# A change to a kernel

A Trainium2 kernel in raw Bass. Each change is traced through the code before it is run; then its result is given, and at the end why.

## The inputs

From the reference program:

~~~python
kernel_name = 'mk_flamingo_gated_d2_seqx_r8_8acec3'
~~~

The reference program's inputs, by name, type and shape:

~~~text
x: float32 [64, 64, 128]
ctx_1024: float32 [64, 64, 128]
mask_BxSxS2_ik1: int32 [64, 64, 64]
g_xattn: float32 [2]
g_ffn: float32 [2]
L0_xattn_Wq_w: float32 [128, 128]
L0_xattn_Wq_b: float32 [128]
L0_xattn_Wk_w: float32 [128, 128]
L0_xattn_Wk_b: float32 [128]
L0_xattn_Wv_w: float32 [128, 128]
L0_xattn_Wv_b: float32 [128]
L0_xattn_Wo_w: float32 [128, 128]
L0_xattn_Wo_b: float32 [128]
L0_ffn_w_gate: float32 [352, 128]
L0_ffn_w_up: float32 [352, 128]
L0_ffn_w_down: float32 [128, 352]
L1_xattn_Wq: float32 [128, 128]
L1_xattn_bq: float32 [128]
L1_xattn_Wk: float32 [128, 128]
L1_xattn_bk: float32 [128]
L1_xattn_Wv: float32 [128, 128]
L1_xattn_bv: float32 [128]
L1_ffn_Wq: float32 [128, 128]
L1_ffn_bq: float32 [128]
L1_ffn_Wk: float32 [128, 128]
L1_ffn_bk: float32 [128]
L1_ffn_Wv: float32 [128, 128]
L1_ffn_bv: float32 [128]
L1_ffn_Wo: float32 [128, 128]
L1_ffn_bo: float32 [128]
L1_ffn_gW: float32 [128, 8]
L1_ffn_gb: float32 [8]
L1_ffn_W1: float32 [8, 128, 256]
L1_ffn_b1: float32 [8, 256]
L1_ffn_W2: float32 [8, 256, 128]
L1_ffn_b2: float32 [8, 128]
L1_ffn_ln1_g: float32 [128]
L1_ffn_ln1_b: float32 [128]
L1_ffn_ln2_g: float32 [128]
L1_ffn_ln2_b: float32 [128]
~~~

## The kernel

This version passes the check below. Parts that the changes do not touch are left out, as marked.

~~~python
import concourse.bass as bass
from concourse import mybir
from contextlib import ExitStack
F32 = mybir.dt.float32
I32 = mybir.dt.int32
ALU = mybir.AluOpType
ACT = mybir.ActivationFunctionType
AX = mybir.AxisListType
def rep(ap, axis, n):
    ap = ap.unsqueeze(axis)
    shape = list(ap.shape)
    shape[axis] = n
    return ap.to_broadcast(shape)
def flamingo_gated_stack(nc, x, ctx_in, mask, g_xattn, g_ffn,
                         wq0, bq0, wk0, bk0, wv0, bv0, wo0, bo0, w_gate, w_up, w_down,
                         wq1, bq1, wk1, bk1, wv1, bv1,
                         fwq, fbq, fwk, fbk, fwv, fbv, fwo, fbo, gw, gb, w1, b1, w2, b2,
                         ln1_g, ln1_b, ln2_g, ln2_b, out):
    NB, S, D = x.shape
    P = 128
    T = 4
    TB = 2 * T
    N = T * P
    GROUPS = NB * S // N
    HD = 8
    HEADS = D // HD
    PAIRS = HEADS // 2
    Q4 = 4
    I = w_gate.shape[0]
    IC = [(0, 128), (128, 128), (256, I - 256)]
    BLK = 16
    E = gw.shape[1]
    FCH = w1.shape[2] // P
    VX = 2 * HD + 1
    EPS = 1e-5
    MAGIC = 1.5 * 2.0 ** 22
    def tiles(ap):
        return ap.rearrange("b s d -> (b s) d").rearrange("(t p) d -> p t d", p=P)
    x_v, c_v, m_v, o_v = tiles(x), tiles(ctx_in), tiles(mask), tiles(out)
    ctx = ExitStack()
    with ctx:
        def sb(name, shape, dt=F32):
            return ctx.enter_context(nc.sbuf_tensor(name, [P] + shape, dt))
        signals = []
        def signal(name):
            signals.append(ctx.enter_context(nc.semaphore(name)))
            return signals[-1]
# ... lines 48 to 65 left out
        WW = 6 * P + I
        wraw = sb("wraw", [WW])
        wqd = wraw
        WBL = WW // BLK
# ... lines 70 to 77 left out
        NSS = 2 * T * HEADS
# ... lines 79 to 83 left out
        QB = T * I // BLK
        NBL = max(WBL, QB)
        amax = sb("amax", [NBL]); scl = sb("scl", [NBL]); rcp = sb("rcp", [NBL])
        WID = max(T * I, WW)
        qa = sb("qa", [WID]); qm = sb("qm", [WID])
# ... lines 89 to 113 left out
        Ra = ctx.enter_context(nc.psum_tensor("Ra", [P, 2 * 512], F32))
        Ga = ctx.enter_context(nc.psum_tensor("Ga", [P, 512], F32))
        Rb = ctx.enter_context(nc.psum_tensor("Rb", [P, 2 * 512], F32))
        Gb = ctx.enter_context(nc.psum_tensor("Gb", [P, 512], F32))
        H = ctx.enter_context(nc.psum_tensor("H", [P, 512], F32))
        Y = ctx.enter_context(nc.psum_tensor("Y", [P, 512], F32))
        Ra0, Ra1, Rb0, Rb1 = Ra[:, 0:512], Ra[:, 512:1024], Rb[:, 0:512], Rb[:, 512:1024]
        ld_0 = ctx.enter_context(nc.semaphore("ld_0"))
        ld_f = ctx.enter_context(nc.semaphore("ld_f"))
        ld_1 = ctx.enter_context(nc.semaphore("ld_1"))
        setup = ctx.enter_context(nc.semaphore("setup"))
        vset = ctx.enter_context(nc.semaphore("vset"))
        w0prep = ctx.enter_context(nc.semaphore("w0prep"))
        wprep = ctx.enter_context(nc.semaphore("wprep"))
# ... lines 128 to 140 left out
        def turn(first=False, layer0=True, layer1=True, experts=True, ahead=None, mask_of=None, behind=None):
            block = nc.Block()
            block.__enter__()
            def run(engine, stages):
                parts = "a" * layer0 + "b" * layer1 + "e" * experts
                for name in ORDER[parts][engine].split():
                    stages[name]()
            @block.sync
            def _(sp):
                def load_xc(g):
                    sp.dma_start(xin[:], x_v[:, bass.ds(g * T, T), :]).then_inc(ld_x, 16)
                    sp.dma_start(cin[:], c_v[:, bass.ds(g * T, T), :]).then_inc(ld_c, 16)
                def row(v):
                    n = v.shape[0]
                    return v.rearrange("(a n) -> a n", a=1).to_broadcast([P, n])
                def col(v):
                    return v.rearrange("(n a) -> n a", a=1)
# ... lines 158 to 199 left out
            def _(pl):
# ... lines 201 to 212 left out
                def norm_rsqrt(sig, m, r):
                    pl.wait_ge(sig, 2)
                    pl.tensor_scalar(r[:, 1], m[:, :, 0], -1.0, None, ALU.mult)
                    pl.tensor_scalar(r[:, 0], m[:, :, 1], EPS, None, ALU.add).then_inc(sig, 1)
                    pl.wait_ge(sig, 3)
                    pl.tensor_tensor(r[:, 0], r[:, 0], mhalf[:], ALU.pow).then_inc(sig, 1)
                    pl.wait_ge(sig, 4)
                    pl.tensor_tensor(r[:, 1], r[:, 1], r[:, 0], ALU.mult).then_inc(sig, 1)
                def a_n1():
                    norm_rsqrt(n1, mv0, rstd0)
                    if first:
# ... lines 224 to 229 left out
                        pl.wait_ge(ld_x, 16)
                    pl.tensor_tensor(xr[:], xin[:], rep(rows[:, 3, :], 1, T), ALU.add).then_inc(s_xb0, 1)
                def a_n2():
                    norm_rsqrt(n2, mv0, rstd0)
                def a_hand():
                    pl.wait_ge(s_ctx, 2)
                    if layer1:
                        pl.wait_ge(s_kv1, 1)
                    pl.tensor_scalar(cTh[:], cT[:], 1.0, None, ALU.mult).then_inc(s_hand, 1)
                def b_n3():
                    norm_rsqrt(n3, mv1, rstd1)
                def b_n4():
                    norm_rsqrt(n4, mv1, rstd1)
                def b_srcb():
                    pl.wait_ge(n4, 6)
                    pl.tensor_tensor(srcb[:], src[:], rep(rows[:, 6, :], 1, T), ALU.add).then_inc(s_sb, 1)
                def b_n5():
                    norm_rsqrt(n5, mv1, rstd1)
                    pl.wait_ge(n5, 6)
                    pl.tensor_tensor(y4[:], y4[:], rep(rows[:, 7, :], 1, T), ALU.mult).then_inc(n5, 1)
                    pl.wait_ge(n5, 7)
                    if experts:
                        pl.wait_ge(s_y0, 2)
                    pl.tensor_tensor(xm[:], y4[:], rep(rows[:, 8, :], 1, T), ALU.add).then_inc(n5, 1)
                def b_xb():
                    if experts:
                        pl.wait_ge(n6, 8)
                    pl.wait_ge(s_a1, 13)
                    pl.tensor_tensor(xb[:], xs[:], rep(rows[:, 10, :], 1, T), ALU.add).then_inc(s_xb, 1)
                def e_end():
                    norm_rsqrt(n6, mv6, rstd6)
                    pl.wait_ge(n6, 6)
                    pl.tensor_tensor(zn[:], zn[:], rep(rows[:, 9, :], 1, T), ALU.mult).then_inc(n6, 1)
# ... lines 263 to 265 left out
            def _(act):
                if first:
                    act.wait_ge(ld_0, 16 * LOADS_0)
                    act.activation(tg[:], gates[:], ACT.Tanh).then_inc(w0prep, 1)
                    act.wait_ge(w0prep, 2)
                    act.activation(w0T[:], Ra0.rearrange("p (w n) -> p w n", w=4), ACT.Copy).then_inc(w0prep, 1)
                def copy(dst, source, sig, step, f=ACT.Copy, **kw):
                    act.wait_ge(sig, step)
                    act.activation(dst, source, f, **kw).then_inc(sig, 1)
                def norm(sig, source, dst, r):
                    act.wait_ge(sig, 5)
                    for t in range(T):
                        last = act.activation(dst[:, t, :], source[:, t, :], ACT.Identity,
                                              scale=r[:, 0, t:t + 1], bias=r[:, 1, t:t + 1])
                    last.then_inc(sig, 1)
                def by_head(dst, source, bias):
                    for j in range(Q4):
                        last = act.activation(dst[:, :, j, :], source.rearrange("p (b s) -> p b s", s=S), ACT.Identity,
                                              scale=headmask[:, j:j + 1], bias=bias(j))
                    return last
                def a_n1x(): norm(n1, xin, xn0, rstd0)
                def a_n2x(): norm(n2, xr, xn0, rstd0)
                def b_n3x(): norm(n3, xh, xn1, rstd1)
                def b_n4x(): norm(n4, xs, src, rstd1)
                def b_n5x(): norm(n5, y4, y4, rstd1)
                def e_endx(): norm(n6, acc, zn, rstd6)
                def a_ctx(): copy(cT[:], Ga[:], s_ctx, 1)
                def a_n1t(): copy(xT0[:], Ga[:], n1, 7)
                def a_qkv(): copy(qk2[:], qk[:], s_qk0, 2, ACT.Square)
                def a_qkt():
                    act.wait_ge(s_qk0, 19)
                    act.activation(kT0[:], Ra0, ACT.Copy).then_inc(s_qk0, 1)
                    by_head(hT0, Ga[:], lambda j: 0.0).then_inc(s_qk0, 1)
                def a_s0(t):
                    copy(A0[:, t % 2, :], Ra[:], s_s0, 2 * t + 1, ACT.Square)
                def a_half(half):
                    act.wait_ge(s_o0, 2 * half + 1)
                    act.activation(o0[0:S, 2 * half:2 * half + 2].rearrange("p t b n -> p (t b n)"), Ga[0:S, :], ACT.Copy)\
                        .then_inc(s_o0, 1)
                def a_o0t(): copy(oT0[:], Ga[:], s_o0, 5)
                def a_wprep():
                    if first:
                        act.wait_ge(wprep, 11)
                        act.activation(wguT[:], Ra[:].rearrange("p (w c) -> p w c", w=2)[:, :, 0:I], ACT.Copy)
                        act.activation(wdT[:, 0:2, :], Ga[:, 0:256].rearrange("p (c n) -> p c n", c=2), ACT.Copy)
                        act.activation(wdT[0:I - 256, 2, :], Ga[0:I - 256, 256:384], ACT.Copy).then_inc(wprep, 1)
                def a_qxt(): copy(xT0[:], Ga[:], s_f, 1)
                def a_gu(t): copy(th[:], Ra[:, 0:I], s_f, 3 + 4 * t, ACT.Tanh, scale=0.5)
                def a_qht():
                    act.wait_ge(s_d, 1)
                    act.activation(hqT[:, 0:2, :], Ra[:].rearrange("p (c n) -> p c n", c=2), ACT.Copy)
                    act.activation(hqT[0:I - 256, 2, :], Ga[0:I - 256, :], ACT.Copy).then_inc(s_d, 1)
                def b_kv1(): copy(k1T[:], Rb1, s_kv1, 1, ACT.Identity, bias=cols[:, 1:2])
                def b_n3t(): copy(xT1[:], Gb[:], n3, 7)
                def b_q1(): copy(q1T[:], Gb[:], s_q1, 1, ACT.Identity, bias=cols[:, 0:1])
                def b_a1s(): copy(sc1[:], sc1[:], s_a1, 5, ACT.Exp, scale=float(D) ** -0.5)
                def b_a1t(): copy(pT1[:], Gb[:], s_a1, 10)
                def b_n4t():
                    act.wait_ge(n4, 7)
                    act.activation(xT1[:], Gb[:], ACT.Copy).then_inc(n4, 1)
                    act.activation(xT2[:], rep(Gb[:].rearrange("p (b s) -> p b s", s=S), 2, 2), ACT.Copy).then_inc(n4, 1)
                def b_k4():
                    act.wait_ge(s_k4, 1)
                    by_head(hT4, Gb[:], lambda j: hbias[:, j:j + 1]).then_inc(s_k4, 1)
                def b_q4(): copy(qT4[:], Gb[:], s_q4, 1, ACT.Identity, bias=cols[:, 2:3])
                def b_s4(t): copy(P4[:], P4[:], s_s4, 7 * t + 3, ACT.Exp, scale=float(HD) ** -0.5)
                def b_t4(t): copy(PT4[:], Rb[:], s_s4, 7 * t + 5)
                def b_o4(): copy(oT4[:], Gb[:], s_y4, 1)
                def b_n5t(): copy(xmT[:], Gb[:], n5, 9)
                def b_gate(): copy(pe_[:], lg[:], s_g, 4, ACT.Exp)
                def b_gatet(): copy(wT[0:E, :], Rb[0:E, 512:1024], s_g, 15)
                def e_relu(k):
                    e, c = divmod(k, FCH)
                    act.wait_ge(s_h, k + 1)
                    if c == 0 and e >= 2:
                        act.wait_ge(s_y, e - 1)
                    act.activation(hid[:, e % 2, c, :], H[:], ACT.Relu, bias=b1_s[:, e, c:c + 1]).then_inc(s_r, 1)
                stages = dict(a_n1x=a_n1x, a_n2x=a_n2x, b_n3x=b_n3x, b_n4x=b_n4x, b_n5x=b_n5x, e_endx=e_endx,
                              a_ctx=a_ctx, a_n1t=a_n1t, a_qkv=a_qkv, a_qkt=a_qkt, a_o0t=a_o0t,
                              a_wprep=a_wprep, a_qxt=a_qxt, a_qht=a_qht, b_kv1=b_kv1, b_n3t=b_n3t, b_q1=b_q1,
                              b_a1s=b_a1s, b_a1t=b_a1t, b_n4t=b_n4t, b_k4=b_k4, b_q4=b_q4, b_o4=b_o4, b_n5t=b_n5t,
                              b_gate=b_gate, b_gatet=b_gatet)
                for t in range(T):
                    stages["a_s0_%d" % t] = lambda t=t: a_s0(t)
                    stages["a_gu_%d" % t] = lambda t=t: a_gu(t)
                    stages["b_s4_%d" % t] = lambda t=t: b_s4(t)
                    stages["b_t4_%d" % t] = lambda t=t: b_t4(t)
                for half in range(2):
                    stages["a_half_%d" % half] = lambda half=half: a_half(half)
# ... lines 355 to 358 left out
            def _(ve):
                def fp4(step, sem, source, dst, width):
                    blocks = width // BLK
                    def by_block(ap):
                        return ap.rearrange("p (b k) -> p b k", k=BLK)
                    s, r = scl[:, 0:blocks], rcp[:, 0:blocks]
                    a, m = qa[:, 0:width], qm[:, 0:width]
                    if step > 0:
                        ve.wait_ge(sem, step)
                    if step == 0:
                        ve.tensor_reduce(amax[:, 0:blocks], by_block(source), AX.X, ALU.max,
                                         apply_absolute_value=True).then_inc(sem, 1)
                    elif step == 1:
                        ve.tensor_scalar(s, amax[:, 0:blocks], 1.0 / 6.0, 1e-12, ALU.mult, ALU.max).then_inc(sem, 1)
                    elif step == 2:
                        ve.reciprocal(r, s).then_inc(sem, 1)
                    elif step == 3:
                        ve.tensor_scalar(r, r, 1.0 - 2.0 ** -23, None, ALU.mult).then_inc(sem, 1)
                    elif step == 4:
                        ve.tensor_tensor(by_block(a), by_block(source), rep(r, 2, BLK), ALU.mult).then_inc(sem, 1)
                    elif step == 5:
                        ve.tensor_scalar(m.bitcast(I32), a.bitcast(I32), 0x7F800000, None, ALU.bitwise_and).then_inc(sem, 1)
                    elif step == 6:
                        ve.tensor_scalar(m, m, 1.0, MAGIC, ALU.max, ALU.mult).then_inc(sem, 1)
                    elif step == 7:
                        ve.tensor_tensor(a, a, m, ALU.add).then_inc(sem, 1)
                    elif step == 8:
                        ve.tensor_tensor(a, a, m, ALU.subtract).then_inc(sem, 1)
                    else:
                        ve.tensor_tensor(by_block(dst), by_block(a), rep(s, 2, BLK), ALU.mult).then_inc(sem, 1)
                if first:
                    for c in (2, 5):
                        ve.memset(wraw[I - 256:P, P * c:P * c + P], 0.0).then_inc(vset, 1)
                def moments(sig, source, st, m):
                    for t in range(T):
                        last = ve.bn_stats(st[:, t, :], source[:, t, :])
                    last.then_inc(sig, 1)
                    ve.wait_ge(sig, 1)
                    for t in range(T):
                        last = ve.bn_aggr(m[:, t, :], st[:, t, :])
                    last.then_inc(sig, 1)
                def flat(ap):
                    return ap[:].rearrange("p t d -> p (t d)")
                def a_n1():
# ... lines 403 to 405 left out
                    if first:
# ... lines 407 to 410 left out
                        ve.tensor_reduce(headmask[:], ident[:].rearrange("p (r j d) -> p j r d", r=Q4, j=Q4), AX.XY,
                                         ALU.add).then_inc(vset, 1)
                        ve.wait_ge(vset, 5)
                def a_hbias():
                    if first:
                        ve.wait_ge(ld_1, 16 * LOADS_1)
                        ve.tensor_tensor(hbias[:], headmask[:], cols[:, 3:4].to_broadcast([P, Q4]), ALU.mult).then_inc(vset, 1)
                        ve.wait_ge(vset, 6)
                def a_qkv():
                    ve.wait_ge(s_qk0, 1)
                    kv = Ra[:].rearrange("p (t w d) -> p t w d", w=2, d=P)
                    ve.tensor_tensor(qk[:, 0], Ga[:].rearrange("p (t d) -> p t d", t=T), rep(rows[:, 0, :], 1, T), ALU.add)
                    ve.tensor_tensor(qk[:, 1], kv[:, :, 0, :], rep(rows[:, 1, :], 1, T), ALU.add).then_inc(s_qk0, 1)
                def a_v0():
                    ve.wait_ge(s_qk0, 1)
                    kv = Ra[:].rearrange("p (t w d) -> p t w d", w=2, d=P)
                    for b in range(2):
                        rng = slice(64 * b, 64 * b + 64)
                        last = ve.tensor_tensor(vb0[rng, :, :, b, :], kv[rng, :, 1, :].rearrange("p t (h d) -> p t h d", d=HD),
                                                rep(rows[rng, 2, :].rearrange("p (h d) -> p h d", d=HD), 1, T), ALU.add)
                    last.then_inc(s_v0, 1)
                def a_ss():
                    ve.wait_ge(s_qk0, 3)
                    ve.tensor_reduce(ss[:], qk2[:].rearrange("p w t (h d) -> p (w t h) d", d=HD), AX.X, ALU.add)\
                        .then_inc(s_qk0, 1)
                def a_l2():
                    ve.wait_ge(s_qk0, 4)
                    ve.tensor_scalar(ss[:], ss[:], 1e-8, None, ALU.add).then_inc(s_qk0, 1)
                    ve.wait_ge(s_qk0, 5)
                    ve.tensor_scalar(rs[:].bitcast(I32), ss[:].bitcast(I32), 1, None, ALU.logical_shift_right)\
                        .then_inc(s_qk0, 1)
                    ve.wait_ge(s_qk0, 6)
                    ve.tensor_scalar(rs[:].bitcast(I32), rs[:].bitcast(I32), -1, 0x5F3759DF, ALU.mult, ALU.add)\
                        .then_inc(s_qk0, 1)
                    ve.tensor_scalar(ssh[:], ss[:], -0.5, None, ALU.mult).then_inc(s_qk0, 1)
                def a_newton(k):
                    step, part = divmod(k, 3)
                    ve.wait_ge(s_qk0, 8 + k)
                    if part == 0:
                        ve.tensor_tensor(rs2[:], rs[:], rs[:], ALU.mult).then_inc(s_qk0, 1)
                    elif part == 1:
                        ve.tensor_tensor(rs2[:], rs2[:], ssh[:], ALU.mult).then_inc(s_qk0, 1)
                    else:
                        ve.scalar_tensor_tensor(out=rs[:], in0=rs2[:], scalar=1.5, in1=rs[:],
                                                op0=ALU.add, op1=ALU.mult).then_inc(s_qk0, 1)
                def a_unit():
                    ve.wait_ge(s_qk0, 17)
                    by8 = qk[:].rearrange("p w t (h d) -> p (w t h) d", d=HD)
                    ve.tensor_tensor(by8, by8, rep(rs[:], 2, HD), ALU.mult).then_inc(s_qk0, 1)
                def a_o0():
                    ve.wait_ge(s_xb0, 1)
                    ve.wait_ge(s_o0, 7)
                    ve.scalar_tensor_tensor(out=flat(xr), in0=Ra0, scalar=tg[:, 0:1], in1=flat(xr),
                                            op0=ALU.mult, op1=ALU.add).then_inc(s_o0, 1)
                def a_n2():
                    ve.wait_ge(s_o0, 8)
                    moments(n2, xr, stats0, mv0)
                def a_qx(step):
                    if step == 0:
                        ve.wait_ge(n2, 6)
                        if first:
                            ve.wait_ge(wprep, 10)
                    fp4(step, s_qx, flat(xn0), flat(xq), N)
                def a_wprep():
                    if first:
                        ve.wait_ge(ld_f, 16 * LOADS_F)
                        ve.wait_ge(vset, 6)
                        ve.wait_ge(s_qk0, 18)
                        for step in range(10):
                            fp4(step, wprep, wraw[:], wqd[:], WW)
                def a_gu(t):
                    ve.wait_ge(s_f, 4 + 4 * t)
                    ve.scalar_tensor_tensor(out=hh[:, t, :], in0=th[:], scalar=1.0, in1=Ra[:, 0:I],
                                            op0=ALU.add, op1=ALU.mult).then_inc(s_f, 1)
                    ve.wait_ge(s_f, 5 + 4 * t)
                    ve.scalar_tensor_tensor(out=hh[:, t, :], in0=hh[:, t, :], scalar=0.5, in1=Ra[:, 512:512 + I],
                                            op0=ALU.mult, op1=ALU.mult).then_inc(s_f, 1)
                def a_qh(step):
                    if step == 0:
                        ve.wait_ge(s_f, 2 + 4 * T)
                    fp4(step, s_qh, flat(hh), flat(hq), T * I)
                def a_dn():
                    ve.wait_ge(s_d, 3)
                    if layer1:
                        ve.wait_ge(s_a1, 13)
                    ve.scalar_tensor_tensor(out=flat(xh), in0=Ra0, scalar=tg[:, 2:3], in1=flat(xr),
                                            op0=ALU.mult, op1=ALU.add).then_inc(s_d, 1)
                def b_mask():
                    ve.tensor_scalar(keep[:], min_[:], 1.0, None, ALU.not_equal).then_inc(s_mask, 1)
                    ve.tensor_scalar(fill[:], min_[:], 1.0, -1.0e9, ALU.is_equal, ALU.mult).then_inc(s_mask, 1)
                def b_kv1():
                    ve.wait_ge(s_kv1, 1)
                    ve.tensor_tensor(v1s[:], Rb0.rearrange("p (t d) -> p t d", t=T), rep(rows[:, 4, :], 1, T), ALU.add)\
                        .then_inc(s_v1, 1)
                def b_n3(): moments(n3, xh, stats1, mv1)
                def b_a1s():
# ... lines 507 to 510 left out
                    ve.wait_ge(s_a1, 2)
                    ve.tensor_tensor(sc1[:], sc1[:], fill[:], ALU.add).then_inc(s_a1, 1)
                    ve.wait_ge(s_a1, 3)
                    ve.tensor_reduce(mx1[:], sc1[:], AX.X, ALU.max).then_inc(s_a1, 1)
                    ve.wait_ge(s_a1, 4)
                    ve.tensor_tensor(sc1[:], sc1[:], rep(mx1[:], 2, S), ALU.subtract).then_inc(s_a1, 1)
                def b_a1p():
                    ve.wait_ge(s_a1, 6)
                    ve.tensor_reduce(sm1[:], sc1[:], AX.X, ALU.add).then_inc(s_a1, 1)
                    ve.wait_ge(s_a1, 7)
                    ve.reciprocal(rc1[:], sm1[:]).then_inc(s_a1, 1)
# ... lines 522 to 526 left out
                def b_a1v():
                    ve.wait_ge(s_a1, 12)
                    ve.scalar_tensor_tensor(out=flat(xs), in0=Rb1, scalar=tg[:, 1:2], in1=flat(xh),
                                            op0=ALU.mult, op1=ALU.add).then_inc(s_a1, 1)
                def b_n4():
                    ve.wait_ge(s_a1, 13)
                    moments(n4, xs, stats1, mv1)
# ... lines 534 to 543 left out
                def b_s4(t):
                    by_s = Rb[:].rearrange("p (h s) -> p h s", s=S)
                    ve.wait_ge(s_s4, 7 * t + 1)
                    ve.tensor_reduce(mx4[:], by_s, AX.X, ALU.max).then_inc(s_s4, 1)
                    ve.wait_ge(s_s4, 7 * t + 2)
                    ve.tensor_tensor(P4[:].rearrange("p (h s) -> p h s", s=S), by_s, rep(mx4[:], 2, S), ALU.subtract)\
                        .then_inc(s_s4, 1)
                def b_t4(t):
                    o = Gb[:, 0:PAIRS * 2 * VX]
                    ve.wait_ge(s_s4, 7 * t + 7)
                    ve.reciprocal(rc4[:], o.rearrange("p (r c x) -> p r c x", c=2, x=VX)[:, :, :, 2 * HD]).then_inc(s_o4, 1)
                    ve.wait_ge(s_o4, 2 * t + 1)
                    for b in range(2):
                        rng = slice(64 * b, 64 * b + 64)
                        v = Gb[rng, 0:PAIRS * 2 * VX].rearrange("p (r c x) -> p r c x", c=2, x=VX)[:, :, b, 0:2 * HD]
                        last = ve.tensor_tensor(on4[rng, t].rearrange("p (r h d) -> p r h d", h=2, d=HD),
                                                v.rearrange("p r (h d) -> p r h d", d=HD), rep(rc4[rng], 3, HD), ALU.mult)
                    last.then_inc(s_o4, 1)
                def b_o4():
                    ve.wait_ge(s_sb, 1)
                    ve.wait_ge(s_y4, 3)
                    ve.tensor_tensor(flat(y4), Rb0, flat(srcb), ALU.add).then_inc(s_y4, 1)
                def b_n5():
                    ve.wait_ge(s_y4, 4)
                    moments(n5, y4, stats1, mv1)
                def b_gate():
                    ve.wait_ge(s_g, 1)
                    ve.tensor_tensor(lg[:], Rb[:, 0:T * E].rearrange("p (t e) -> p t e", t=T), rep(gb_s[:], 1, T), ALU.add)\
                        .then_inc(s_g, 1)
                    ve.wait_ge(s_g, 2)
                    ve.tensor_reduce(gm[:], lg[:], AX.X, ALU.max).then_inc(s_g, 1)
                    ve.wait_ge(s_g, 3)
                    ve.tensor_tensor(lg[:], lg[:], rep(gm[:], 2, E), ALU.subtract).then_inc(s_g, 1)
                def b_rank():
                    ve.wait_ge(s_g, 5)
                    ve.tensor_reduce(gm[:], pe_[:], AX.X, ALU.add).then_inc(s_g, 1)
                    ve.wait_ge(s_g, 6)
                    ve.reciprocal(gm[:], gm[:]).then_inc(s_g, 1)
# ... lines 582 to 588 left out
                    ve.wait_ge(s_g, 11)
                    ve.tensor_tensor(cmp[:], cmp[:], cme[:], ALU.add).then_inc(s_g, 1)
                    ve.wait_ge(s_g, 12)
                    ve.tensor_reduce(rank[:], cmp[:], AX.X, ALU.add).then_inc(s_g, 1)
                    ve.wait_ge(s_g, 13)
                    if experts:
# ... lines 595 to 597 left out
                def e_base():
                    ve.wait_ge(s_y0, 1)
                    ve.tensor_tensor(flat(acc), Y[:], flat(xm), ALU.add).then_inc(s_y0, 1)
                def e_add(e):
                    ve.wait_ge(s_y, e + 1)
# ... lines 603 to 611 left out
                def e_end():
                    ve.wait_ge(s_acc, E)
                    moments(n6, acc, stats6, mv6)
                def e_out():
                    ve.wait_ge(n6, 7)
                    ve.tensor_tensor(outb[:], zn[:], xb[:], ALU.add).then_inc(n6, 1)
                stages = dict(a_n1=a_n1, a_qkv=a_qkv, a_v0=a_v0, a_ss=a_ss, a_l2=a_l2, a_unit=a_unit,
                              a_o0=a_o0, a_n2=a_n2, a_wprep=a_wprep, a_dn=a_dn,
                              a_hbias=a_hbias, b_mask=b_mask, b_kv1=b_kv1, b_n3=b_n3, b_a1s=b_a1s, b_a1p=b_a1p,
                              b_a1v=b_a1v, b_n4=b_n4, b_v4=b_v4, b_o4=b_o4, b_n5=b_n5,
                              b_gate=b_gate, b_rank=b_rank, e_base=e_base, e_end=e_end,
                              e_out=e_out)
                for t in range(T):
                    stages["a_gu_%d" % t] = lambda t=t: a_gu(t)
                    stages["b_s4_%d" % t] = lambda t=t: b_s4(t)
                    stages["b_t4_%d" % t] = lambda t=t: b_t4(t)
                for k in range(9):
                    stages["a_newton_%d" % k] = lambda k=k: a_newton(k)
                for step in range(10):
                    stages["a_qx_%d" % step] = lambda step=step: a_qx(step)
                    stages["a_qh_%d" % step] = lambda step=step: a_qh(step)
                for e in range(E):
                    stages["e_add_%d" % e] = lambda e=e: e_add(e)
                run("VectorE", stages)
            @block.tensor
            def _(pe):
                def mm(o, l, r, start=True, stop=True):
                    return pe.matmul(o, l, r, start=start, stop=stop)
                def turned(dst, source):
                    for t in range(T):
                        last = pe.transpose(dst[:, P * t:P * t + P], source[:, t, :], ident[:])
                    return last
                if first:
# ... lines 645 to 647 left out
                    turned(Ra, raw0).then_inc(w0prep, 1)
                def a_ctx():
                    if first:
                        pe.wait_ge(ld_c, 16)
                    turned(Ga, cin).then_inc(s_ctx, 1)
                def a_n1t():
                    pe.wait_ge(n1, 6)
                    pe.wait_ge(s_ctx, 2)
                    turned(Ga, xn0).then_inc(n1, 1)
                def a_kv():
                    if first:
                        pe.wait_ge(w0prep, 3)
                    pe.wait_ge(s_ctx, 2)
                    for t in range(T):
                        mm(Ra[:, 2 * P * t:2 * P * t + 2 * P], cT[:, P * t:P * t + P], w0T[:, 1:3, :].rearrange("p w n -> p (w n)"))
                def a_q():
                    pe.wait_ge(n1, 8)
                    for t in range(T):
                        last = mm(Ga[:, P * t:P * t + P], xT0[:, P * t:P * t + P], w0T[:, 0, :])
                    last.then_inc(s_qk0, 1)
                def a_qkt():
                    pe.wait_ge(s_v0, 1)
                    pe.wait_ge(s_qk0, 18)
                    turned(Ga, qk[:, 0])
                    turned(Ra, qk[:, 1]).then_inc(s_qk0, 1)
# ... lines 673 to 685 left out
                def head_at(h):
                    r, j = divmod(h, Q4)
                    return 512 * (r % 2) + 256 * (r // 2) + 64 * j
                def a_s0(t):
                    if t == 0:
                        pe.wait_ge(s_qk0, 21)
                    else:
                        pe.wait_ge(s_s0, 2 * t)
                    scores(Ra, t, kT0, hT0, s_row0).then_inc(s_s0, 1)
                def a_av(t):
# ... lines 696 to 701 left out
                    if t % 2:
                        last.then_inc(s_o0, 1)
                def a_o0t():
                    pe.wait_ge(s_o0, 4)
                    for t in range(T):
                        for b in range(2):
                            tb = 2 * t + b
                            last = pe.transpose(Ga[:, S * tb:S * tb + S], o0[0:S, t, b, :], ident[0:S, 0:S])
                    last.then_inc(s_o0, 1)
                def a_o0():
                    pe.wait_ge(s_o0, 6)
                    for t in range(T):
                        last = mm(Ra[:, P * t:P * t + P], oT0[:, P * t:P * t + P], w0T[:, 3, :])
                    last.then_inc(s_o0, 1)
                def a_wprep():
                    if first:
                        pe.wait_ge(wprep, 10)
                        pe.wait_ge(s_f, 2)
                        for i in range(2):
                            for c, (a, n) in enumerate(IC):
                                pe.transpose(Ra[:, 512 * i + a:512 * i + a + n],
                                             wqd[0:n, (3 * i + c) * P:(3 * i + c + 1) * P], ident[0:n, 0:n])
                        for c, (a, n) in enumerate(IC):
                            last = pe.transpose(Ga[0:n, P * c:P * c + P], wqd[:, 6 * P + a:6 * P + a + n], ident[:])
                        last.then_inc(wprep, 1)
                        pe.wait_ge(wprep, 12)
                def a_qxt():
                    pe.wait_ge(s_qx, 10)
                    turned(Ga, xq).then_inc(s_f, 1)
                def a_gu(t):
                    pe.wait_ge(s_f, 2 + 4 * t)
                    mm(Ra[:, 0:I], xT0[:, P * t:P * t + P], wguT[:, 0, :])
                    mm(Ra[:, 512:512 + I], xT0[:, P * t:P * t + P], wguT[:, 1, :]).then_inc(s_f, 1)
                def a_qht():
                    pe.wait_ge(s_qh, 10)
                    for c, (a, n) in enumerate(IC):
                        dst = (Ra0, Ra1, Ga)[c]
                        for t in range(T):
                            last = pe.transpose(dst[0:n, P * t:P * t + P], hq[:, t, a:a + n], ident[:])
                    last.then_inc(s_d, 1)
                def a_dn():
                    pe.wait_ge(s_d, 2)
                    for t in range(T):
                        for c, (a, n) in enumerate(IC):
                            last = mm(Ra[:, P * t:P * t + P], hqT[0:n, c, P * t:P * t + P], wdT[0:n, c, :],
                                      c == 0, c == 2)
                    last.then_inc(s_d, 1)
                def b_kv1():
                    mm(Rb1, wdir[:, 1, :], cTh[:])
                    for t in range(T):
                        last = mm(Rb[:, P * t:P * t + P], cTh[:, P * t:P * t + P], wdir[:, 2, :])
                    last.then_inc(s_kv1, 1)
                def b_n3t():
                    pe.wait_ge(n3, 6)
                    turned(Gb, xn1).then_inc(n3, 1)
                def b_q1():
                    pe.wait_ge(n3, 8)
                    mm(Gb[:], wdir[:, 0, :], xT1[:]).then_inc(s_q1, 1)
# ... lines 760 to 768 left out
                def b_a1t():
                    pe.wait_ge(s_a1, 9)
                    turned(Gb, pbd).then_inc(s_a1, 1)
                def b_a1v():
                    pe.wait_ge(s_a1, 11)
                    for t in range(T):
                        last = mm(Rb[:, 512 + P * t:512 + P * t + P], pT1[:, P * t:P * t + P], v1s[:, t, :])
                    last.then_inc(s_a1, 1)
                def b_n4t():
                    pe.wait_ge(n4, 6)
                    turned(Gb, src).then_inc(n4, 1)
                def b_k4():
                    pe.wait_ge(n4, 9)
                    mm(Gb[:], wdir[:, 4, :], xT1[:]).then_inc(s_k4, 1)
                def b_v4():
                    pe.wait_ge(s_a1, 13)
                    for b in range(TB):
                        last = mm(Rb[:, P * b:P * b + P], xT2[:, b].rearrange("p w s -> p (w s)"), wdir[:, 5, :])
                    last.then_inc(s_v4, 1)
                def b_q4():
                    pe.wait_ge(s_k4, 2)
                    mm(Gb[:], wdir[:, 3, :], xT1[:]).then_inc(s_q4, 1)
                def b_s4(t):
                    if t == 0:
                        pe.wait_ge(s_k4, 2)
                        pe.wait_ge(s_q4, 2)
                        pe.wait_ge(s_v4, 2)
                    scores(Rb, t, qT4, hT4, s_row4).then_inc(s_s4, 1)
                def b_t4(t):
                    pe.wait_ge(s_s4, 7 * t + 4)
                    for pr in range(PAIRS):
                        a = head_at(2 * pr)
                        last = pe.transpose(Rb[:, P * pr:P * pr + P], P4[:, a:a + P], ident[:])
                    last.then_inc(s_s4, 1)
                def b_av(t):
                    pe.wait_ge(s_s4, 7 * t + 6)
                    if t > 0:
                        pe.wait_ge(s_o4, 2 * t)
                    for pr in range(PAIRS):
                        last = mm(Gb[:, 2 * VX * pr:2 * VX * pr + 2 * VX], PT4[:, P * pr:P * pr + P],
                                  vh4[:, 2 * t:2 * t + 2, pr, :])
                    last.then_inc(s_s4, 1)
                def b_o4t():
                    pe.wait_ge(s_o4, 2 * T)
                    turned(Gb, on4).then_inc(s_y4, 1)
                def b_o4():
                    pe.wait_ge(s_y4, 2)
                    for t in range(T):
                        last = mm(Rb[:, P * t:P * t + P], oT4[:, P * t:P * t + P], wdir[:, 6, :])
                    last.then_inc(s_y4, 1)
                def b_n5t():
                    pe.wait_ge(n5, 8)
                    turned(Gb, xm).then_inc(n5, 1)
                def b_gate():
                    pe.wait_ge(n5, 10)
                    for t in range(T):
                        last = mm(Rb[:, E * t:E * t + E], xmT[:, P * t:P * t + P], gw_s[:])
                    last.then_inc(s_g, 1)
                def b_gatet():
                    pe.wait_ge(s_g, 14)
                    for t in range(T):
                        last = pe.transpose(Rb[0:E, 512 + P * t:512 + P * t + P], wgt[:, t, :], ident[:])
                    last.then_inc(s_g, 1)
                def e_hid(k):
                    e, c = divmod(k, FCH)
                    if k > 0:
                        pe.wait_ge(s_r, k)
                    mm(H[:], w1_s[:, e, P * c:P * c + P], xmT[:]).then_inc(s_h, 1)
                def e_bias():
                    for t in range(T):
                        last = mm(Y[:, P * t:P * t + P], wT[0:E, P * t:P * t + P], b2_s[0:E, :])
                    last.then_inc(s_y0, 1)
# ... lines 841 to 869 left out
        turn(first=True, layer1=False, experts=False, ahead=1, mask_of=0)
# ... lines 871 to 876 left out
ORDER = {
    "abe": {
        "TensorE": """
            a_ctx e_hid_0 b_kv1 a_n1t a_kv a_q e_hid_1 e_bias b_n3t e_hid_2 b_q1 b_a1s e_out_0 e_hid_3 b_a1t
            a_qkt b_a1v e_hid_4 a_s0_0 e_out_1 b_n4t a_s0_1 b_k4 a_av_0 b_v4 a_s0_2 b_q4 a_av_1 e_hid_5 b_s4_0
            a_s0_3 e_hid_6 a_av_2 b_t4_0 a_av_3 e_hid_7 a_o0t b_av_0 a_o0 b_s4_1 e_out_2 e_hid_8 b_t4_1 e_out_3
            b_av_1 e_hid_9 b_s4_2 e_hid_10 a_qxt e_out_4 a_gu_0 b_t4_2 e_hid_11 a_gu_1 b_av_2 a_gu_2 b_s4_3
            a_gu_3 e_hid_12 e_out_5 b_t4_3 e_hid_13 b_av_3 e_hid_14 b_o4t b_o4 e_out_6 e_hid_15 e_out_7 b_n5t
            a_qht b_gate a_dn b_gatet""",
        "ScalarE": """
            a_ctx e_relu_0 a_n1x b_kv1 a_n1t b_n3x e_relu_1 a_qkv b_n3t b_q1 e_relu_2 b_a1s e_relu_3 b_a1t a_qkt
            e_relu_4 b_n4x a_s0_0 b_n4t a_s0_1 b_k4 b_q4 e_relu_5 a_s0_2 a_half_0 b_s4_0 e_relu_6 a_s0_3 b_t4_0
            a_half_1 a_o0t e_relu_7 b_s4_1 a_n2x e_relu_8 b_t4_1 e_relu_9 a_qxt e_relu_10 b_s4_2 a_gu_0 b_t4_2
            a_gu_1 e_relu_11 a_gu_2 a_gu_3 b_s4_3 e_relu_12 b_t4_3 e_relu_13 b_o4 e_relu_14 e_relu_15 b_n5x
            b_n5t a_qht b_gate e_endx b_gatet""",
        "VectorE": """
            a_n1 b_n3 b_mask b_kv1 a_qkv a_v0 a_ss a_l2 a_newton_0 a_newton_1 a_newton_2 a_newton_3 a_newton_4
            a_newton_5 e_base a_newton_6 b_a1s a_newton_7 a_newton_8 b_a1p a_unit b_a1v b_n4 e_add_0 b_v4
            e_add_1 b_s4_0 b_t4_0 a_o0 a_n2 b_s4_1 e_add_2 a_qx_0 a_qx_1 a_qx_2 a_qx_3 a_qx_4 a_qx_5 e_add_3
            a_qx_6 a_qx_7 a_qx_8 b_t4_1 a_qx_9 b_s4_2 a_gu_0 a_gu_1 b_t4_2 e_add_4 a_gu_2 b_s4_3 a_gu_3 a_qh_0
            a_qh_1 a_qh_2 a_qh_3 a_qh_4 b_t4_3 a_qh_5 a_qh_6 e_add_5 b_o4 b_n5 a_qh_7 e_add_6 a_qh_8 a_qh_9
            e_add_7 e_end b_gate b_rank e_out a_dn""",
        "GpSimd": """
            a_n1 b_n3 b_n4 a_hand b_srcb a_n2 b_n5 e_end b_xb""",
    },
    "ab": {
        "TensorE": """
            a_ctx b_kv1 a_n1t a_kv a_q b_n3t b_q1 b_a1s b_a1t b_a1v a_qkt a_s0_0 b_n4t a_s0_1 b_k4 b_v4 a_av_0
            a_s0_2 b_q4 a_av_1 b_s4_0 a_s0_3 a_av_2 b_t4_0 a_av_3 a_o0t b_av_0 a_o0 b_s4_1 b_t4_1 b_av_1 b_s4_2
            a_qxt a_gu_0 b_t4_2 a_gu_1 b_av_2 a_gu_2 b_s4_3 a_gu_3 b_t4_3 b_av_3 b_o4t b_o4 b_n5t a_qht b_gate
            a_dn b_gatet""",
        "ScalarE": """
            a_ctx a_n1x b_kv1 a_n1t b_n3x b_n3t a_qkv b_q1 b_a1s b_a1t a_qkt b_n4x a_s0_0 b_n4t a_s0_1 b_k4 b_q4
            a_s0_2 a_half_0 b_s4_0 a_s0_3 b_t4_0 a_half_1 a_o0t b_s4_1 a_n2x b_t4_1 a_qxt b_s4_2 a_gu_0 b_t4_2
            a_gu_1 a_gu_2 a_gu_3 b_s4_3 b_t4_3 b_o4 b_n5x b_n5t a_qht b_gate b_gatet""",
        "VectorE": """
            a_n1 b_mask b_n3 b_kv1 a_qkv a_v0 a_ss a_l2 a_newton_0 b_a1s a_newton_1 a_newton_2 b_a1p a_newton_3
            a_newton_4 a_newton_5 a_newton_6 a_newton_7 a_newton_8 a_unit b_a1v b_n4 b_v4 b_s4_0 b_t4_0 a_o0
            a_n2 b_s4_1 a_qx_0 a_qx_1 a_qx_2 a_qx_3 a_qx_4 a_qx_5 a_qx_6 a_qx_7 a_qx_8 a_qx_9 b_t4_1 b_s4_2
            a_gu_0 a_gu_1 b_t4_2 a_gu_2 b_s4_3 a_gu_3 a_qh_0 a_qh_1 a_qh_2 a_qh_3 a_qh_4 b_t4_3 a_qh_5 a_qh_6
            b_o4 b_n5 a_qh_7 a_qh_8 a_qh_9 b_gate b_rank a_dn""",
        "GpSimd": """
            a_n1 b_n3 a_hand b_n4 b_srcb a_n2 b_n5 b_xb""",
    },
    "be": {
        "TensorE": """
            b_kv1 e_bias e_hid_0 b_n3t b_q1 e_hid_1 b_a1s e_out_0 b_a1t e_hid_2 b_a1v e_hid_3 e_out_1 b_n4t
            e_hid_4 b_k4 b_v4 e_hid_5 b_q4 e_hid_6 b_s4_0 e_out_2 b_t4_0 e_hid_7 b_av_0 b_s4_1 e_hid_8 e_out_3
            b_t4_1 e_hid_9 b_av_1 b_s4_2 e_hid_10 e_out_4 e_hid_11 b_t4_2 e_hid_12 b_av_2 b_s4_3 e_hid_13
            e_out_5 b_t4_3 b_av_3 e_hid_14 b_o4t b_o4 e_out_6 e_hid_15 e_out_7 b_n5t b_gate b_gatet""",
# ... lines 927 to 934 left out
            e_out b_rank""",
        "GpSimd": """
            b_n3 b_n4 b_srcb b_n5 e_end b_xb""",
    },
    "a": {
        "TensorE": """
            a_ctx a_n1t a_kv a_q a_qkt a_s0_0 a_s0_1 a_av_0 a_s0_2 a_av_1 a_s0_3 a_av_2 a_av_3 a_o0t a_o0 a_qxt
            a_wprep a_gu_0 a_gu_1 a_gu_2 a_gu_3 a_qht a_dn""",
        "ScalarE": """
            a_ctx a_n1x a_n1t a_qkv a_qkt a_s0_0 a_s0_1 a_s0_2 a_half_0 a_s0_3 a_half_1 a_o0t a_n2x a_qxt
            a_wprep a_gu_0 a_gu_1 a_gu_2 a_gu_3 a_qht""",
        "VectorE": """
            a_n1 a_qkv a_v0 a_ss a_l2 a_newton_0 a_newton_1 a_newton_2 a_newton_3 a_newton_4 a_newton_5
            a_newton_6 a_newton_7 a_newton_8 a_unit a_hbias a_wprep a_o0 a_n2 a_qx_0 a_qx_1 a_qx_2 a_qx_3 a_qx_4
            a_qx_5 a_qx_6 a_qx_7 a_qx_8 a_qx_9 a_gu_0 a_gu_1 a_gu_2 a_gu_3 a_qh_0 a_qh_1 a_qh_2 a_qh_3 a_qh_4
            a_qh_5 a_qh_6 a_qh_7 a_qh_8 a_qh_9 a_dn""",
        "GpSimd": """
            a_n1 a_hand a_n2""",
    },
    "e": {
        "TensorE": """
            e_hid_0 e_hid_1 e_bias e_hid_2 e_out_0 e_hid_3 e_hid_4 e_out_1 e_hid_5 e_hid_6 e_out_2 e_hid_7
            e_hid_8 e_out_3 e_hid_9 e_hid_10 e_out_4 e_hid_11 e_hid_12 e_out_5 e_hid_13 e_hid_14 e_out_6
            e_hid_15 e_out_7""",
        "ScalarE": """
# ... lines 960 to 967 left out
_INS = ['x', 'ctx_1024', 'mask_BxSxS2_ik1', 'g_xattn', 'g_ffn',
# ... lines 969 to 974 left out
_OUTS = [((64, 64, 128), 'float32')]
def kernel(**inputs):
# ... lines 977 to 982 left out
    for name in _INS:
# ... lines 984 to 988 left out
        args.append(nc.dram_tensor(f"in_{name}_dram", a.shape, _mybir.dt.from_np(a.dtype), kind="ExternalInput").ap())
    for i, (shape, dtype) in enumerate(_OUTS):
        dt = _mybir.dt.from_np(_np.dtype(dtype))
        args.append(nc.dram_tensor(f"out_{i}_dram", shape, dt, kind="ExternalOutput").ap())
# ... lines 993 to 996 left out
~~~

## The check

Each version is built for the chip and then run in the instruction-level simulator with its race detector on. The run must end, and the outputs must be finite and agree with the reference within bounds. A version can fail by a data race, a semaphore race, a deadlock, NaN or inf, wrong values, a read of memory that it has not written, or a refusal by the build. The simulator fills memory that was never written with NaN and refuses most reads of bytes that still belong to an earlier tile.

## Change 1, to the kernel above

~~~diff
--- before.py
+++ after.py
@@ -305,10 +305,17 @@
                 def a_o0t(): copy(oT0[:], Ga[:], s_o0, 5)
                 def a_wprep():
                     if first:
-                        act.wait_ge(wprep, 11)
+                        act.wait_ge(wprep, 10)
                         act.activation(wguT[:], Ra[:].rearrange("p (w c) -> p w c", w=2)[:, :, 0:I], ACT.Copy)
                         act.activation(wdT[:, 0:2, :], Ga[:, 0:256].rearrange("p (c n) -> p c n", c=2), ACT.Copy)
                         act.activation(wdT[0:I - 256, 2, :], Ga[0:I - 256, 256:384], ACT.Copy).then_inc(wprep, 1)
+                def magnitude(sem, width):
+                    copy(qm[:, 0:width], qa[:, 0:width], sem, 5, ACT.Abs, scale=2.0 ** 22)
+                def a_wmag():
+                    if first:
+                        magnitude(wprep, WW)
+                def a_qxm(): magnitude(s_qx, N)
+                def a_qhm(): magnitude(s_qh, T * I)
                 def a_qxt(): copy(xT0[:], Ga[:], s_f, 1)
                 def a_gu(t): copy(th[:], Ra[:, 0:I], s_f, 3 + 4 * t, ACT.Tanh, scale=0.5)
                 def a_qht():
@@ -342,7 +349,7 @@
                     act.activation(hid[:, e % 2, c, :], H[:], ACT.Relu, bias=b1_s[:, e, c:c + 1]).then_inc(s_r, 1)
                 stages = dict(a_n1x=a_n1x, a_n2x=a_n2x, b_n3x=b_n3x, b_n4x=b_n4x, b_n5x=b_n5x, e_endx=e_endx,
                               a_ctx=a_ctx, a_n1t=a_n1t, a_qkv=a_qkv, a_qkt=a_qkt, a_o0t=a_o0t,
-                              a_wprep=a_wprep, a_qxt=a_qxt, a_qht=a_qht, b_kv1=b_kv1, b_n3t=b_n3t, b_q1=b_q1,
+                              a_wprep=a_wprep, a_qxm=a_qxm, a_qhm=a_qhm, a_wmag=a_wmag, a_qxt=a_qxt, a_qht=a_qht, b_kv1=b_kv1, b_n3t=b_n3t, b_q1=b_q1,
                               b_a1s=b_a1s, b_a1t=b_a1t, b_n4t=b_n4t, b_k4=b_k4, b_q4=b_q4, b_o4=b_o4, b_n5t=b_n5t,
                               b_gate=b_gate, b_gatet=b_gatet)
                 for t in range(T):
@@ -369,21 +376,17 @@
                         ve.tensor_reduce(amax[:, 0:blocks], by_block(source), AX.X, ALU.max,
                                          apply_absolute_value=True).then_inc(sem, 1)
                     elif step == 1:
-                        ve.tensor_scalar(s, amax[:, 0:blocks], 1.0 / 6.0, 1e-12, ALU.mult, ALU.max).then_inc(sem, 1)
+                        ve.tensor_scalar(s, amax[:, 0:blocks], -1.0 / 6.0, -1e-12, ALU.mult, ALU.min).then_inc(sem, 1)
                     elif step == 2:
                         ve.reciprocal(r, s).then_inc(sem, 1)
                     elif step == 3:
-                        ve.tensor_scalar(r, r, 1.0 - 2.0 ** -23, None, ALU.mult).then_inc(sem, 1)
+                        ve.tensor_scalar(r, r, 2.0 ** -23 - 1.0, None, ALU.mult).then_inc(sem, 1)
                     elif step == 4:
                         ve.tensor_tensor(by_block(a), by_block(source), rep(r, 2, BLK), ALU.mult).then_inc(sem, 1)
-                    elif step == 5:
-                        ve.tensor_scalar(m.bitcast(I32), a.bitcast(I32), 0x7F800000, None, ALU.bitwise_and).then_inc(sem, 1)
                     elif step == 6:
-                        ve.tensor_scalar(m, m, 1.0, MAGIC, ALU.max, ALU.mult).then_inc(sem, 1)
+                        ve.scalar_tensor_tensor(out=a, in0=m, scalar=MAGIC, in1=a, op0=ALU.max, op1=ALU.add).then_inc(sem, 1)
                     elif step == 7:
-                        ve.tensor_tensor(a, a, m, ALU.add).then_inc(sem, 1)
-                    elif step == 8:
-                        ve.tensor_tensor(a, a, m, ALU.subtract).then_inc(sem, 1)
+                        ve.scalar_tensor_tensor(out=a, in0=m, scalar=MAGIC, in1=a, op0=ALU.max, op1=ALU.subtract).then_inc(sem, 1)
                     else:
                         ve.tensor_tensor(by_block(dst), by_block(a), rep(s, 2, BLK), ALU.mult).then_inc(sem, 1)
                 if first:
@@ -469,14 +472,14 @@
                     if step == 0:
                         ve.wait_ge(n2, 6)
                         if first:
-                            ve.wait_ge(wprep, 10)
+                            ve.wait_ge(wprep, 9)
                     fp4(step, s_qx, flat(xn0), flat(xq), N)
                 def a_wprep():
                     if first:
                         ve.wait_ge(ld_f, 16 * LOADS_F)
                         ve.wait_ge(vset, 6)
                         ve.wait_ge(s_qk0, 18)
-                        for step in range(10):
+                        for step in (0, 1, 2, 3, 4, 6, 7, 8):
                             fp4(step, wprep, wraw[:], wqd[:], WW)
                 def a_gu(t):
                     ve.wait_ge(s_f, 4 + 4 * t)
@@ -627,7 +630,7 @@
                     stages["b_t4_%d" % t] = lambda t=t: b_t4(t)
                 for k in range(9):
                     stages["a_newton_%d" % k] = lambda k=k: a_newton(k)
-                for step in range(10):
+                for step in (0, 1, 2, 3, 4, 6, 7, 8):
                     stages["a_qx_%d" % step] = lambda step=step: a_qx(step)
                     stages["a_qh_%d" % step] = lambda step=step: a_qh(step)
                 for e in range(E):
@@ -715,7 +718,7 @@
                     last.then_inc(s_o0, 1)
                 def a_wprep():
                     if first:
-                        pe.wait_ge(wprep, 10)
+                        pe.wait_ge(wprep, 9)
                         pe.wait_ge(s_f, 2)
                         for i in range(2):
                             for c, (a, n) in enumerate(IC):
@@ -724,16 +727,16 @@
                         for c, (a, n) in enumerate(IC):
                             last = pe.transpose(Ga[0:n, P * c:P * c + P], wqd[:, 6 * P + a:6 * P + a + n], ident[:])
                         last.then_inc(wprep, 1)
-                        pe.wait_ge(wprep, 12)
+                        pe.wait_ge(wprep, 11)
                 def a_qxt():
-                    pe.wait_ge(s_qx, 10)
+                    pe.wait_ge(s_qx, 9)
                     turned(Ga, xq).then_inc(s_f, 1)
                 def a_gu(t):
                     pe.wait_ge(s_f, 2 + 4 * t)
                     mm(Ra[:, 0:I], xT0[:, P * t:P * t + P], wguT[:, 0, :])
                     mm(Ra[:, 512:512 + I], xT0[:, P * t:P * t + P], wguT[:, 1, :]).then_inc(s_f, 1)
                 def a_qht():
-                    pe.wait_ge(s_qh, 10)
+                    pe.wait_ge(s_qh, 9)
                     for c, (a, n) in enumerate(IC):
                         dst = (Ra0, Ra1, Ga)[c]
                         for t in range(T):
@@ -886,15 +889,15 @@
         "ScalarE": """
             a_ctx e_relu_0 a_n1x b_kv1 a_n1t b_n3x e_relu_1 a_qkv b_n3t b_q1 e_relu_2 b_a1s e_relu_3 b_a1t a_qkt
             e_relu_4 b_n4x a_s0_0 b_n4t a_s0_1 b_k4 b_q4 e_relu_5 a_s0_2 a_half_0 b_s4_0 e_relu_6 a_s0_3 b_t4_0
-            a_half_1 a_o0t e_relu_7 b_s4_1 a_n2x e_relu_8 b_t4_1 e_relu_9 a_qxt e_relu_10 b_s4_2 a_gu_0 b_t4_2
+            a_half_1 a_o0t e_relu_7 b_s4_1 a_n2x e_relu_8 b_t4_1 e_relu_9 a_qxm a_qxt e_relu_10 b_s4_2 a_gu_0 b_t4_2
             a_gu_1 e_relu_11 a_gu_2 a_gu_3 b_s4_3 e_relu_12 b_t4_3 e_relu_13 b_o4 e_relu_14 e_relu_15 b_n5x
-            b_n5t a_qht b_gate e_endx b_gatet""",
+            b_n5t a_qhm a_qht b_gate e_endx b_gatet""",
         "VectorE": """
             a_n1 b_n3 b_mask b_kv1 a_qkv a_v0 a_ss a_l2 a_newton_0 a_newton_1 a_newton_2 a_newton_3 a_newton_4
             a_newton_5 e_base a_newton_6 b_a1s a_newton_7 a_newton_8 b_a1p a_unit b_a1v b_n4 e_add_0 b_v4
-            e_add_1 b_s4_0 b_t4_0 a_o0 a_n2 b_s4_1 e_add_2 a_qx_0 a_qx_1 a_qx_2 a_qx_3 a_qx_4 a_qx_5 e_add_3
-            a_qx_6 a_qx_7 a_qx_8 b_t4_1 a_qx_9 b_s4_2 a_gu_0 a_gu_1 b_t4_2 e_add_4 a_gu_2 b_s4_3 a_gu_3 a_qh_0
-            a_qh_1 a_qh_2 a_qh_3 a_qh_4 b_t4_3 a_qh_5 a_qh_6 e_add_5 b_o4 b_n5 a_qh_7 e_add_6 a_qh_8 a_qh_9
+            e_add_1 b_s4_0 b_t4_0 a_o0 a_n2 b_s4_1 e_add_2 a_qx_0 a_qx_1 a_qx_2 a_qx_3 a_qx_4 e_add_3
+            a_qx_6 a_qx_7 a_qx_8 b_t4_1 b_s4_2 a_gu_0 a_gu_1 b_t4_2 e_add_4 a_gu_2 b_s4_3 a_gu_3 a_qh_0
+            a_qh_1 a_qh_2 a_qh_3 a_qh_4 b_t4_3 a_qh_6 e_add_5 b_o4 b_n5 a_qh_7 e_add_6 a_qh_8
             e_add_7 e_end b_gate b_rank e_out a_dn""",
         "GpSimd": """
             a_n1 b_n3 b_n4 a_hand b_srcb a_n2 b_n5 e_end b_xb""",
@@ -907,14 +910,14 @@
             a_dn b_gatet""",
         "ScalarE": """
             a_ctx a_n1x b_kv1 a_n1t b_n3x b_n3t a_qkv b_q1 b_a1s b_a1t a_qkt b_n4x a_s0_0 b_n4t a_s0_1 b_k4 b_q4
-            a_s0_2 a_half_0 b_s4_0 a_s0_3 b_t4_0 a_half_1 a_o0t b_s4_1 a_n2x b_t4_1 a_qxt b_s4_2 a_gu_0 b_t4_2
-            a_gu_1 a_gu_2 a_gu_3 b_s4_3 b_t4_3 b_o4 b_n5x b_n5t a_qht b_gate b_gatet""",
+            a_s0_2 a_half_0 b_s4_0 a_s0_3 b_t4_0 a_half_1 a_o0t b_s4_1 a_n2x b_t4_1 a_qxm a_qxt b_s4_2 a_gu_0 b_t4_2
+            a_gu_1 a_gu_2 a_gu_3 b_s4_3 b_t4_3 b_o4 b_n5x b_n5t a_qhm a_qht b_gate b_gatet""",
         "VectorE": """
             a_n1 b_mask b_n3 b_kv1 a_qkv a_v0 a_ss a_l2 a_newton_0 b_a1s a_newton_1 a_newton_2 b_a1p a_newton_3
             a_newton_4 a_newton_5 a_newton_6 a_newton_7 a_newton_8 a_unit b_a1v b_n4 b_v4 b_s4_0 b_t4_0 a_o0
-            a_n2 b_s4_1 a_qx_0 a_qx_1 a_qx_2 a_qx_3 a_qx_4 a_qx_5 a_qx_6 a_qx_7 a_qx_8 a_qx_9 b_t4_1 b_s4_2
-            a_gu_0 a_gu_1 b_t4_2 a_gu_2 b_s4_3 a_gu_3 a_qh_0 a_qh_1 a_qh_2 a_qh_3 a_qh_4 b_t4_3 a_qh_5 a_qh_6
-            b_o4 b_n5 a_qh_7 a_qh_8 a_qh_9 b_gate b_rank a_dn""",
+            a_n2 b_s4_1 a_qx_0 a_qx_1 a_qx_2 a_qx_3 a_qx_4 a_qx_6 a_qx_7 a_qx_8 b_t4_1 b_s4_2
+            a_gu_0 a_gu_1 b_t4_2 a_gu_2 b_s4_3 a_gu_3 a_qh_0 a_qh_1 a_qh_2 a_qh_3 a_qh_4 b_t4_3 a_qh_6
+            b_o4 b_n5 a_qh_7 a_qh_8 b_gate b_rank a_dn""",
         "GpSimd": """
             a_n1 b_n3 a_hand b_n4 b_srcb a_n2 b_n5 b_xb""",
     },
@@ -941,13 +944,11 @@
             a_ctx a_n1t a_kv a_q a_qkt a_s0_0 a_s0_1 a_av_0 a_s0_2 a_av_1 a_s0_3 a_av_2 a_av_3 a_o0t a_o0 a_qxt
             a_wprep a_gu_0 a_gu_1 a_gu_2 a_gu_3 a_qht a_dn""",
         "ScalarE": """
-            a_ctx a_n1x a_n1t a_qkv a_qkt a_s0_0 a_s0_1 a_s0_2 a_half_0 a_s0_3 a_half_1 a_o0t a_n2x a_qxt
-            a_wprep a_gu_0 a_gu_1 a_gu_2 a_gu_3 a_qht""",
+            a_ctx a_n1x a_n1t a_qkv a_wmag a_qkt a_s0_0 a_s0_1 a_s0_2 a_half_0 a_s0_3 a_half_1 a_o0t a_n2x a_qxm a_qxt
+            a_wprep a_gu_0 a_gu_1 a_gu_2 a_gu_3 a_qhm a_qht""",
         "VectorE": """
             a_n1 a_qkv a_v0 a_ss a_l2 a_newton_0 a_newton_1 a_newton_2 a_newton_3 a_newton_4 a_newton_5
-            a_newton_6 a_newton_7 a_newton_8 a_unit a_hbias a_wprep a_o0 a_n2 a_qx_0 a_qx_1 a_qx_2 a_qx_3 a_qx_4
-            a_qx_5 a_qx_6 a_qx_7 a_qx_8 a_qx_9 a_gu_0 a_gu_1 a_gu_2 a_gu_3 a_qh_0 a_qh_1 a_qh_2 a_qh_3 a_qh_4
-            a_qh_5 a_qh_6 a_qh_7 a_qh_8 a_qh_9 a_dn""",
+            a_newton_6 a_newton_7 a_newton_8 a_unit a_hbias a_wprep a_o0 a_n2 a_qx_0 a_qx_1 a_qx_2 a_qx_3 a_qx_4 a_qx_6 a_qx_7 a_qx_8 a_gu_0 a_gu_1 a_gu_2 a_gu_3 a_qh_0 a_qh_1 a_qh_2 a_qh_3 a_qh_4 a_qh_6 a_qh_7 a_qh_8 a_dn""",
         "GpSimd": """
             a_n1 a_hand a_n2""",
     },
~~~

### Trace

1. The diff, hunk by hunk.
 - ScalarE `a_wprep`: the wait on `wprep` goes from 11 to 10. New `magnitude` writes `qm` from `qa` with `ACT.Abs`, scale 2^22, waiting for 5 and incrementing by one. It serves `wprep`, `s_qx` and `s_qh` through `a_wmag`, `a_qxm` and `a_qhm`.
 - ScalarE `stages`: three new names.
 - `fp4`: steps 1 and 3 change sign, steps 5 and 8 go, and steps 6 and 7 become `scalar_tensor_tensor` on `qa` and `qm`. The final multiply is now reached as step 8.
 - VectorE: `a_qx` waits `wprep` 9. The step lists become (0, 1, 2, 3, 4, 6, 7, 8).
 - TensorE: `wprep` 10 to 9 and 12 to 11; `s_qx` and `s_qh` 10 to 9.
 - `ORDER` for "abe", "ab" and "a": the new ScalarE stages are inserted and the VectorE steps 5 and 9 removed.

2. Signs. Step 1 gives s = min(-amax/6, -1e-12), so s is negative. Step 2 gives a negative r, and step 3 multiplies by `2.0 ** -23 - 1.0`, making r positive. Step 4 then gives a the sign of the source, as before. Step 7 computes max(m, MAGIC) - a, with a already holding a + m, so the result is -q. Step 8 multiplies -q by the negative s and restores q·|s|. The signs close.

3. Does the new rounding constant keep the grid? MAGIC is 1.5·2^22, where the fp32 spacing is 0.5. For |a| = 1.2, |a|·2^22 is below MAGIC, so the spacing stays 0.5. For |a| = 2.5, m = 10485760, which is at least 2^23, so the spacing is 1, and the tie goes to 2. For |a| = 5, m = 20971520 with spacing 2, and 5 ties to 4. The old code gave the same values. For |a| one unit below 2 or 4, the sum crosses a power of two and can land one grid step off. That needs a value within a few ulps of 2 or 4, so its effect on the outputs is tiny. The grid holds otherwise.

4. Operands. `magnitude` reads and writes SBUF on ScalarE in fp32 with a constant scale. The Trainium skill's page "ScalarE: Activation LUTs" says ACTIVATE computes func(scale·in + bias) and lists abs as a filler in every set, with a budget of 1 ULP. `scalar_tensor_tensor` takes `qm` and `qa`, both on 128 partitions starting at 0, so the two inputs share a quadrant. `copy` accepts `f` as its fifth positional argument and passes `scale` on. Nothing is illegal here.

5. Semaphore counts, for any of the three semaphores. Steps 0 to 4 take it to 5. ScalarE waits for 5 and makes 6. `if step > 0: ve.wait_ge(sem, step)` makes step 6 wait for 6 and leave 7, step 7 wait for 7 and leave 8, and step 8 wait for 8 and leave 9. Consumers wait for 9. For `wprep`, TensorE makes 10, ScalarE waits for 10 and makes 11, and TensorE waits for 11. The counts agree.

6. Is `qm` or `qa` shared unsafely between quantizations? `qm` for `s_qh` is written after `s_qh` reaches 5. VectorE had by then passed its own wait for `s_qx` at 8, which follows step 7's last read of `qm`. `qa` is rewritten by `a_qh_4` after ScalarE's read of it, since VectorE waited for `s_qx` at 6. For `wprep` to `s_qx`, `ve.wait_ge(wprep, 9)` closes it.

7. Turn "a", stage order. ScalarE runs `a_qkv a_wmag a_qkt`. `a_wmag` needs VectorE's `a_wprep` steps 0 to 4, which need `ld_f`, `vset` 6 and `s_qk0` 18. The 18 comes from `a_unit`, whose ScalarE input is `a_qkv`, before `a_wmag`. The `ld_f` loads are issued in omitted lines. `a_qxm` stands after `a_n2x`, and VectorE's `a_qx_0` needs only `n2` at 6, made by `a_n2x`. `a_qhm` stands after `a_gu_3`; VectorE's `a_qh_4` follows its own `a_gu_3`. No cycle shows in this turn.

8. Turn "abe", `a_qxm`. On ScalarE it follows `b_t4_1 e_relu_9`. `b_t4_1` waits for `s_s4` at 12, from TensorE's `b_t4_1`, which waits for 11, made by ScalarE's `b_s4_1`. `e_relu_9` waits for `s_h` at 10 from `e_hid_9`, behind `b_av_1`, which needs `s_s4` 13 and `s_o4` 2. The latter comes from VectorE's `b_t4_0`. The printed waits therefore need nothing after VectorE's `a_qx_4`, and `e_out` is omitted. `a_qx_6` can be served.

9. Turn "ab", `a_qhm`. The VectorE list reads `a_qh_4 b_t4_3 a_qh_6 b_o4 b_n5 a_qh_7`. The ScalarE list reads `b_o4 b_n5x b_n5t a_qhm a_qht`. Can `a_qh_6` receive its 6?
 - After `a_qh_0` to `a_qh_4`, `s_qh` is 5.
 - `a_qh_6` executes `ve.wait_ge(s_qh, 6)`. The only increment that takes it to 6 is in ScalarE's `magnitude(s_qh, T * I)`.
 - ScalarE must first pass `b_n5x`, that is `norm(n5, y4, y4, rstd1)`, which begins with `act.wait_ge(sig, 5)`.
 - `n5` starts with VectorE's `moments(n5, y4, stats1, mv1)`, two increments. GpSimd's `norm_rsqrt` waits for 2 and adds three more, reaching 5.
 - That `moments` sits in VectorE's `b_n5`, issued after `a_qh_6`.
 VectorE waits for ScalarE and ScalarE waits, through GpSimd, for VectorE. The cycle is closed.

10. Could an old value of `s_qh` free it? The waits are absolute numbers within each turn, for instance `pe.wait_ge(s_qh, 9)`, so each turn must begin from zero. The resetting lines are omitted. In the kernel before the change, step 5 was VectorE's own and supplied the 6 itself, so the interleaving of `b_o4` and `b_n5` there was harmless.

11. Turn "abe" for the same pair. VectorE has `b_t4_3 a_qh_6 e_add_5 b_o4 b_n5`, and ScalarE has `b_n5x b_n5t a_qhm a_qht`. The same cycle stands. `b_n5t` adds a second blocked link, as it needs `n5` at 9.

12. Weighing. Signs, rounding, operand legality, buffer reuse and the turn "a" close. The cycle between `a_qh_6` and `b_n5x` does not depend on timing, because each engine issues its own waits in list order. The first turn should complete, and the first turn that joins layers 0 and 1 should stop with `s_qh` at 5 and `n5` at 0. The forecast is a deadlock.

Verdict before the run: it deadlocks (chance of passing: 3 in 100).

### Result

The version deadlocked.

~~~text
DeadlockException: Deadlock detected!
simulate(): machine quiescent with 58 timeline(s) still parked — deadlock:
  core 0 I-1356: parked on SemWait { wait: SyncWait { sync_type: semaphore, id: 139, ant_name: Some("n5"), wait_mode: sem_ge_imm, wait_value: Some(8), wait_reg: None }, receive_overhead_ns: 29 }
  core 0 I-1374: parked on DeviceAcquir
~~~

## Trying a fix

Step 9 found this, and step 11 its "abe" twin. The message's `n5` wait for 8 is TensorE's `b_n5t`, starved behind that cycle; the second line is cut. A repair must put `a_qhm` before `b_n5x` in both lists, and in "abe" also before `e_relu_15`, likely held behind `e_add_5`.

~~~diff
--- before.py
+++ after.py
@@ -891,6 +891,6 @@
             e_relu_4 b_n4x a_s0_0 b_n4t a_s0_1 b_k4 b_q4 e_relu_5 a_s0_2 a_half_0 b_s4_0 e_relu_6 a_s0_3 b_t4_0
             a_half_1 a_o0t e_relu_7 b_s4_1 a_n2x e_relu_8 b_t4_1 e_relu_9 a_qxm a_qxt e_relu_10 b_s4_2 a_gu_0 b_t4_2
-            a_gu_1 e_relu_11 a_gu_2 a_gu_3 b_s4_3 e_relu_12 b_t4_3 e_relu_13 b_o4 e_relu_14 e_relu_15 b_n5x
-            b_n5t a_qhm a_qht b_gate e_endx b_gatet""",
+            a_gu_1 e_relu_11 a_gu_2 a_gu_3 b_s4_3 e_relu_12 b_t4_3 a_qhm e_relu_13 b_o4 e_relu_14 e_relu_15 b_n5x
+            b_n5t a_qht b_gate e_endx b_gatet""",
         "VectorE": """
             a_n1 b_n3 b_mask b_kv1 a_qkv a_v0 a_ss a_l2 a_newton_0 a_newton_1 a_newton_2 a_newton_3 a_newton_4
@@ -912,5 +912,5 @@
             a_ctx a_n1x b_kv1 a_n1t b_n3x b_n3t a_qkv b_q1 b_a1s b_a1t a_qkt b_n4x a_s0_0 b_n4t a_s0_1 b_k4 b_q4
             a_s0_2 a_half_0 b_s4_0 a_s0_3 b_t4_0 a_half_1 a_o0t b_s4_1 a_n2x b_t4_1 a_qxm a_qxt b_s4_2 a_gu_0 b_t4_2
-            a_gu_1 a_gu_2 a_gu_3 b_s4_3 b_t4_3 b_o4 b_n5x b_n5t a_qhm a_qht b_gate b_gatet""",
+            a_gu_1 a_gu_2 a_gu_3 b_s4_3 b_t4_3 a_qhm b_o4 b_n5x b_n5t a_qht b_gate b_gatet""",
         "VectorE": """
             a_n1 b_mask b_n3 b_kv1 a_qkv a_v0 a_ss a_l2 a_newton_0 b_a1s a_newton_1 a_newton_2 b_a1p a_newton_3
~~~

After `b_t4_3`, `a_qhm` needs only `s_qh` at 5. VectorE's `a_qh_4` follows `a_gu_3`, whose ScalarE work is already issued, so `a_qh_6` gets its 6 and `b_n5` can run. Counts and buffer ordering stay unchanged. The risks are a left-out wait in `e_out` that ties the engines differently, and the new rounding near 2 and 4, which the deadlock may have hidden. Both look small against the closed cycle. Chance of passing: 90 in 100.

The patched version passed the check.

The pass confirms that moving `a_qhm` ahead of `b_n5x` cures the cycle in the simulator; the patched version was not run on a chip. Neither hunk was tested alone. The cause's "must" is too strong: in "ab", placing `a_qh_6` after `b_n5` would also open the cycle. Its "likely held behind `e_add_5`" guessed at left-out lines. ScalarE now waits for `a_qh_4` before `b_o4` and, in "abe", `e_relu_13`.

## Why change 1 failed

The rule comes from the code: each engine takes its stages in `ORDER` order, so a wait can be met only if nothing ahead of its producer needs a later stage of the waiting engine. Before the change `fp4` step 5 kept producer and wait on VectorE. A chip would hang too (not run): the Trainium skill's "Debugging Trainium Hangs" names an unsatisfiable set of semaphore waits as a cause.

The trace in hindsight. The forecast was right, and step 9 decided it.

Step 7 is false in one clause: `a_qx_0` "needs only `n2` at 6". Turn "a" runs with `first=True`, so it also runs `ve.wait_ge(wprep, 9)`, met by VectorE's earlier `a_wprep`.

Step 10's start from zero rested on left-out reset lines; the deadlock agrees with it. Step 8 left `e_out` open and step 7 the `ld_f` loads. The patched version passes with `a_qxm` and `a_wmag` where they were, which settles both for the simulator. It also bears out the signs of step 2 and settles the rounding doubt of step 3, within the check's bounds.

To carry over. When one step of a single-engine chain moves to another engine in a kernel with fixed per-engine stage lists, check in every list that nothing ahead of the moved stage waits, directly or through other engines, for work that the first engine issues after the step now waiting on it.
